# Modulated transformer block: causal attention, then a top-two mixture of experts

A Trainium2 kernel in Tile, and a series of changes to it. Each change is traced through the code, then its result is given.

The prologue computes the modulation, normalizes batch 0 and builds its queries, keys and values. The main loop then runs 16 units of four heads each: TensorE forms scores, ScalarE exponentiates them, and VectorE takes the row maxima of the next unit. Those maxima are written by `max_rows` into one row per head of `qTs`, so that the score matmul itself carries the softmax shift. Other work (normalization, projections, gating, routing) is cut into closures that wait in the queues `todo`, `gates`, `soon`, `choices` and `sends` and are popped step by step; a final loop runs the expert blocks after the first two. Tracked dependencies between tiles, in the order in which the code issues accesses, place the semaphores.

## The inputs

The reference program's inputs, by name, type and shape:

~~~text
L0_attn_x: float32 [4, 1024, 256]
L0_attn_W_qkv: float32 [768, 256]
L0_attn_b_qkv: float32 [768]
L0_attn_W_o: float32 [256, 256]
L0_attn_b_o: float32 [256]
L0_ffn_gate_w: float32 [256, 8]
L0_ffn_w1: float32 [8, 256, 512]
L0_ffn_w2: float32 [8, 512, 256]
L0_c: float32 [4, 256]
L0_wmod: float32 [256, 1536]
~~~

## The kernel

This version passes the check below. Parts that the changes do not touch are left out, as marked.

~~~python
from collections import deque
from contextlib import ExitStack
import concourse.bass as bass
import concourse.tile as tile
from concourse import mybir
from concourse.masks import make_identity
from concourse._compat import with_exitstack
F32 = mybir.dt.float32
I32 = mybir.dt.int32
BF16 = mybir.dt.bfloat16
AF = mybir.ActivationFunctionType
ALU = mybir.AluOpType
AX = mybir.AxisListType
PSUM = bass.MemoryType.PSUM
DRAM = bass.MemoryType.DRAM
P = 128
D = 256
NDC = D // P
H = 16
DH = D // H
HW = 32
NQD = H * HW // P
E = 8
FF = 512
NFC = FF // P
BLK = 256
RW = D + 3
EPS = 1e-5
MASKED = -(2.0**127)
SCALE = 1.0 / DH**0.5
def layer_norm_pieces(nc, pool, x_b, eps, tag):
    nt = x_b.shape[1]
    mv = pool.tile([P, nt, 2], F32, tag=f"mv{tag}", name=f"mv{tag}")
    rs = pool.tile([P, nt], F32, tag=f"rs{tag}", name=f"rs{tag}")
    def stats(t):
        st = pool.tile([P, 6], F32, tag=f"st{tag}", name=f"st{tag}")
        nc.vector.bn_stats(st, x_b[:, t, :])
        nc.vector.bn_aggr(mv[:, t, :], st)
    def inverse():
        ve = pool.tile([P, nt], F32, tag=f"ve{tag}", name=f"ve{tag}")
# ... lines 41 to 43 left out
        nw = pool.tile([P, nt], F32, tag=f"nw{tag}", name=f"nw{tag}")
# ... lines 45 to 49 left out
def normalized(nc, pool, x_b, mv, rs, half, tag):
    xn = pool.tile([P, 4, D], F32, tag=f"xn{tag}", name=f"xn{tag}")
    for i in range(4):
        t = 4 * half + i
        nc.vector.tensor_scalar(
            xn[:, i, :], x_b[:, t, :], mv[:, t, 0:1], rs[:, t : t + 1], ALU.subtract, ALU.mult
        )
    return xn
def transposed(nc, ps, xn, dc, ident, out, scale, bias):
    for i in range(4):
        nc.tensor.transpose(ps[:, i * P : (i + 1) * P], xn[:, i, dc * P : (dc + 1) * P], ident)
    nc.scalar.activation(out, ps, AF.Identity, bias=bias, scale=scale)
# ... lines 62 to 79 left out
):
    nc = tc.nc
    B, T, _ = x.shape
    NT = T // P
    NH = T // 512
    NTOK = B * T
    HALF = BLK // 2
    NHALF = E + 1
    NFULL = ((2 * NTOK - E) // HALF + E - NHALF) // 2
    NB = NFULL + NHALF
    EARLY = -(-(2 * (NTOK - T) - E * (BLK - 1)) // BLK)
    ROWS = NTOK + BLK
    JUNK = E * ROWS
    const = ctx.enter_context(tc.tile_pool(name="const", bufs=1))
    xpool = ctx.enter_context(tc.tile_pool(name="xpool", bufs=1))
    dram = ctx.enter_context(tc.tile_pool(name="dram", bufs=1, space=DRAM))
    slots = dram.tile([JUNK + BLK, RW], F32, name="slots")
    blank = dram.tile([BLK, RW], F32, name="blank")
    mods = dram.tile([B, 4, D], F32, name="mods")
    def ctile(shape, name, dtype=F32):
        return const.tile(shape, dtype, tag=name, name=name)
    xs = [xpool.tile([P, NT, D], F32, tag=f"x{b}", name=f"x{b}") for b in range(B)]
# ... lines 102 to 138 left out
    def counted(pattern, name, base=0, channel=0):
        shape = [P, *(n for _, n in pattern)]
        i = ctile(shape, name + "_i", I32)
        nc.gpsimd.iota(i, pattern=pattern, base=base, channel_multiplier=channel)
        f = ctile(shape, name)
        nc.gpsimd.tensor_copy(f, i)
        return i, f
# ... lines 146 to 165 left out
    rp = ctx.enter_context(tc.tile_pool(name="rp", bufs=1))
    def tmp(name, shape, dtype=F32):
        return rp.tile(shape, dtype, tag=name, name=name)
    def apart(inst, group, others, reason):
        for o in others:
            tc.declare_no_dep(inst, group=o, reason=reason)
        tc.add_to_no_dep_group(group, inst)
    def in_order(inst):
        tc.keep_in_program_order(inst)
    def route_pieces(b, misc):
        route = {}
        def begin():
            route["md"] = tmp("md", [P, 2, D])
            for k in range(2):
                nc.sync.dma_start(out=route["md"][:, k, :], in_=mods[b, 2 + k, :].partition_broadcast(P))
            route["ln"], route["ln_pieces"] = layer_norm_pieces(nc, rp, xs[b], eps, "b")
        def ln(*ks):
            for k in ks:
                route["ln_pieces"][k]()
# ... lines 185 to 214 left out
        def compare():
            lg = route["lg"]
            other = lg.unsqueeze(2).to_broadcast([P, NT, E, E])
            own = lg.unsqueeze(3).to_broadcast([P, NT, E, E])
            route["gt"], route["eq"] = tmp("gt", [P, NT, E, E]), tmp("eq", [P, NT, E, E])
            in_order(nc.vector.tensor_tensor(route["gt"], other, own, ALU.is_gt))
            nc.vector.tensor_tensor(route["eq"], other, own, ALU.is_equal)
        def count():
            gt, eq = route["gt"], route["eq"]
            in_order(nc.vector.tensor_tensor(eq, eq, lower.unsqueeze(1).to_broadcast([P, NT, E, E]), ALU.mult))
            nc.vector.tensor_tensor(gt, gt, eq, ALU.add)
        def ranks():
            route["rank"] = tmp("rank", [P, NT, E])
            in_order(nc.vector.tensor_reduce(route["rank"], route["gt"], AX.X, ALU.add))
            route["sels"], route["tops"] = [None] * 2, [None] * 2
            select(0)
        def select(k):
            route["sels"][k] = s = tmp(f"sel{k}", [P, NT, E])
            in_order(nc.vector.tensor_scalar(s, route["rank"], float(k), None, ALU.is_equal))
            pr = tmp("pr", [P, NT, E])
            nc.vector.tensor_tensor(pr, s, route["lg"], ALU.mult)
            route["tops"][k] = top = tmp(f"top{k}", [P, NT])
            nc.vector.tensor_reduce(top, pr, AX.X, ALU.add)
        def second():
            select(1)
            tops = route["tops"]
            route["ex"] = ex = tmp("ex", [P, NT])
            nc.vector.tensor_tensor(ex, tops[1], tops[0], ALU.subtract)
            nc.scalar.activation(ex, ex, AF.Exp)
        def shares():
            ex, wa = route["ex"], tmp("wa", [P, NT])
            in_order(nc.vector.tensor_scalar(wa, ex, 1.0, None, ALU.add))
            nc.vector.reciprocal(top_w[:, b, 0, :], wa)
            nc.vector.tensor_tensor(top_w[:, b, 1, :], top_w[:, b, 0, :], ex, ALU.mult)
            route["both"] = tmp("both", [P, NT, E])
            nc.vector.tensor_tensor(route["both"], route["sels"][0], route["sels"][1], ALU.add)
        def sums():
            if b > 0:
                in_order(nc.vector.tensor_copy(cumt[:, 0, :], cumt[:, NT, :]))
            for t in range(NT):
                nc.vector.tensor_tensor(cumt[:, t + 1, :], cumt[:, t, :], route["both"][:, t, :], ALU.add)
# ... lines 256 to 292 left out
    def piece_of(words):
        calls = []
        for w in words:
            if callable(w):
                calls.append((w, []))
            else:
                calls[-1][1].append(w)
        return lambda: [f(*a) for f, a in calls]
    def counts(misc):
        ps = misc()[:, 0:E]
        nc.tensor.matmul(ps, ones, cumt[:, NT, :], start=True, stop=True)
        count = tmp("count", [P, E])
        nc.vector.tensor_copy(count, ps)
        return count
    def n_blocks(count, least, name):
        n = NTOK // BLK
        first = tmp("first_n", [P, n])
        nc.vector.tensor_scalar(first, steps, float(least), None, ALU.add)
        more = tmp("more", [P, E, n])
        nc.vector.tensor_tensor(
# ... lines 313 to 317 left out
    def ends_of(nb):
        ends = tmp("ends", [P, E, E])
        nc.vector.tensor_tensor(ends, nb.unsqueeze(1).to_broadcast([P, E, E]), upto, ALU.mult)
        end = tmp("end", [P, E])
        nc.vector.tensor_reduce(end, ends, AX.X, ALU.add)
        return end
    def fill_table(table, nb, end, skip, size=BLK):
# ... lines 325 to 334 left out
        nc.vector.tensor_tensor(width, width, nb, ALU.add)
        nc.vector.tensor_tensor(past, past, width.unsqueeze(1).to_broadcast([P, n, E]), ALU.mult)
        nc.vector.tensor_reduce(first, past, AX.X, ALU.add)
        nc.vector.scalar_tensor_tensor(first, blocks[:, 0:n], skip[:, 0:1], first, ALU.add, ALU.subtract)
        nc.vector.tensor_scalar(first, first, float(size), None, ALU.mult)
        nc.vector.tensor_scalar(live, expert, float(E), None, ALU.is_lt)
        nc.vector.tensor_tensor(first, first, live, ALU.mult)
        nc.vector.scalar_tensor_tensor(first, expert, float(ROWS), first, ALU.mult, ALU.add)
        nc.vector.tensor_scalar(expert, expert, float(E - 1), None, ALU.min)
        nc.vector.tensor_copy(table[:, 0, :], expert)
        nc.vector.tensor_copy(table[:, 1, :], first)
    def fitting(out, nb, end, n):
        ahead = tmp("ahead", [P, E])
        nc.vector.tensor_tensor(ahead, end, nb, ALU.subtract)
        nc.vector.tensor_scalar(ahead, ahead, -1.0, float(n), ALU.mult, ALU.add)
        nc.vector.tensor_scalar(ahead, ahead, 0.0, None, ALU.max)
        nc.vector.tensor_tensor(out[:, 0:E], ahead, nb, ALU.min)
    def early_pieces(misc):
        route = {}
        def ends():
            route["full"] = n_blocks(counts(misc), BLK, "full")
            route["end"] = ends_of(route["full"])
        def table():
            nc.vector.memset(taken, 0.0)
            fill_table(tables[0], route["full"], route["end"], taken)
        def rest():
            fitting(taken, route["full"], route["end"], EARLY)
            nc.vector.tensor_copy(taken[:, E : E + 1], taken[:, E - 1 : E])
        return [ends, table, rest]
    def late_pieces(misc):
# ... lines 365 to 376 left out
        def halves():
            nc.vector.tensor_tensor(taken2[:, 0:E], taken2[:, 0:E], taken[:, 0:E], ALU.add)
            nc.vector.tensor_scalar(taken2[:, 0:E], taken2[:, 0:E], 2.0, None, ALU.mult)
            nc.vector.tensor_copy(taken2[:, E : E + 1], taken2[:, E - 1 : E])
            nb = route["nb"]
# ... lines 382 to 393 left out
    NJ = BLK // P
# ... lines 395 to 399 left out
    def number(i, k, top, engine):
        table, at = tables[grid[i][0]], grid[i][1]
        return nc.values_load(
            table[0:1, k, at : at + 1], engines=[engine], min_val=0, max_val=top,
            skip_runtime_bounds_check_because="the table is made on the chip",
        )
    def fetch_rows(i, xb):
        r = number(i, 1, JUNK, mybir.EngineType.SP)
        got = nc.sync.dma_start(
            out=xb, in_=slots[bass.ds(r, P * xb.shape[1]), :].rearrange("(p j) d -> p j d", p=P)
        ).ins
        if i < EARLY:
            apart(got, "early", ("last", "blanks"), "a full block has no later tokens and no blanks")
    def load_weights(i, wa, wb):
        e = number(i, 0, E - 1, mybir.EngineType.SP)
        nc.sync.dma_start(out=wa, in_=w1[bass.ds(e, 1)].rearrange("a (c p) f -> p (a c) f", p=P))
        nc.sync.dma_start(out=wb, in_=w2[bass.ds(e, 1)].rearrange("a (c p) d -> p (a c) d", p=P))
        return wa, wb
    def gates_of(xb, share, gs):
# ... lines 419 to 421 left out
        )
        nc.vector.tensor_tensor(share, share, xb[:, :, D + 1 : D + 2].to_broadcast([P, nj, B]), ALU.mult)
        for j in range(nj):
            nc.vector.tensor_scalar(gs[:, j, :], gb[:, 0, :], share[:, j, 0:1], None, ALU.mult)
            for b in range(1, B):
                nc.vector.scalar_tensor_tensor(
                    gs[:, j, :], gb[:, b, :], share[:, j, b : b + 1], gs[:, j, :], ALU.mult, ALU.add
                )
        return gs
    def turned(xb, ps, xt):
        for dc in range(NDC):
            for j in range(xb.shape[1]):
                nc.tensor.transpose(ps[:, dc, j * P : (j + 1) * P], xb[:, j, dc * P : (dc + 1) * P], ident)
        nc.vector.tensor_copy(xt, ps)
        return xt
# ... lines 437 to 450 left out
    def answered(i, xb, hs, w, gs, ps, y):
# ... lines 452 to 458 left out
        for j in range(nj):
            nc.vector.tensor_tensor(y[:, j, :], ps[:, j, :], gs[:, j, :], ALU.mult)
            added = nc.gpsimd.indirect_dma_start(
                out=out_rows, out_offset=bass.IndirectOffsetOnAxis(ap=xb[:, j, D : D + 1].bitcast(I32), axis=0),
                in_=y[:, j, :], in_offset=None, bounds_check=NTOK - 1, oob_is_err=False, compute_op=ALU.add,
            ).ins
            others = (f"block{i}", "begun last") if i < FIRST else (f"block{i}",)
            apart(added, f"block{i}", others, "a token is once at most in a block, and early ones have none of the last batch")
    FIRST = 2
    with ExitStack() as actx:
        def pool(name, bufs, **kw):
            return actx.enter_context(tc.tile_pool(name=name, bufs=bufs, **kw))
# ... lines 471 to 480 left out
        dnp = actx.enter_context(tc.tile_pool(name="dnp", bufs=3, space=DRAM))
        ps_sc = pool("ps_sc", 7, space=PSUM)
        ps_av = pool("ps_av", 1, space=PSUM)
        def atile(shape, name):
            return apool.tile(shape, F32, tag=name, name=name)
        def load(ap_in, shape, name, eng=nc.sync):
            t = atile(shape, name)
            eng.dma_start(out=t, in_=ap_in)
            return t
        nc.scalar.dma_start(out=sc, in_=cT.rearrange("(c p) b -> p c b", p=P))
        wm = [[pp.tile([P, 512], F32, tag="pt", name="wm") for _ in range(NDC)] for _ in range(3)]
        def load_modulation(n, eng):
            for dc in range(NDC):
                eng.dma_start(out=wm[n][dc], in_=wmod[dc * P : (dc + 1) * P, 512 * n : 512 * (n + 1)])
        load_modulation(0, nc.scalar)
        padded = []
        for name, w in (("qc", wq), ("kc", wk)):
            padded.append(qkc.tile([P, T], F32, tag=name, name="padded").rearrange("p (c h w) -> p c h w", c=NDC, w=HW))
            nc.sync.dma_start(out=padded[-1], in_=w.rearrange("(c p) (h w) -> p c h w", p=P, w=HW))
        bq_s, bk_s = atile([P, 2], "bq_s"), atile([P, 2], "bk_s")
        for src, dst in ((bq, bq_s), (bk, bk_s)):
            for a in range(2):
                nc.sync.dma_start(
# ... lines 504 to 519 left out
        NU = B * NQD
        vaug = [None] * 2
        vaug[B % 2] = atile([P, NT, H, HW], f"vaug{B % 2}")
        qTs, kTs = [None] * 3, [None] * 3
        for i in ((NU - 3) % 3, (NU - 2) % 3):
            qTs[i], kTs[i] = atile([P, T], f"qT{i}"), atile([P, T], f"kT{i}")
        vaug[(B - 1) % 2] = atile([P, NT, H, HW], f"vaug{(B - 1) % 2}")
        i = (NU - 1) % 3
        qTs[i], kTs[i] = atile([P, T], f"qT{i}"), atile([P, T], f"kT{i}")
        for i in range(3):
            nc.gpsimd.memset(qTs[i], 0.0)
            nc.scalar.copy(kTs[i], extra.to_broadcast([P, T]))
            if i < 2:
                nc.gpsimd.tensor_copy(
                    (wq_s, wk_s)[i].rearrange("p c (h d) -> p c h d", d=DH), padded[i][:, :, :, 0:DH]
                )
        for v in vaug:
            nc.gpsimd.memset(v[:, :, :, DH:HW], 1.0)
        zrows = dnp.tile([4, T], F32, tag="zrows", name="zrows")
        nc.sync.dma_start(out=zrows, in_=qTs[0][0:4, :])
        unused = atile([P, 512], "unused")
        st = {}
        def bank(name):
            return ps_sc.tile([P, 512], F32, tag="sc", name=name)
        def misc():
            return bank("ps_mi")
        def modulate():
# ... lines 547 to 554 left out
            nc.vector.tensor_copy(modT, ps)
            nc.vector.tensor_scalar(scale1[:, 0:2, :], modT[:, 2:4, :], 1.0, None, ALU.add)
        def modulate_rest():
            def tile():
                return ocp.tile([P, T], F32, tag="oc", name="mod")[0:B].rearrange("b (i d) -> b i d", d=D)
# ... lines 560 to 565 left out
            g = rest[:, 0:4:3, :]
            nc.vector.tensor_scalar(sg, g, 0.0, 2.0, ALU.is_ge, ALU.mult)
            nc.vector.scalar_tensor_tensor(g, g, -1.0, g, ALU.mult, ALU.max)
            nc.vector.tensor_scalar(g, g, 0.25, None, ALU.max)
            nc.vector.scalar_tensor_tensor(rows[:, 0:2, :], sg, -1.0, g, ALU.add, ALU.mult)
            nc.vector.tensor_scalar(rows[:, 2, :], rest[:, 2, :], 1.0, None, ALU.add)
            nc.vector.tensor_copy(rows[:, 3, :], rest[:, 1, :])
            nc.sync.dma_start(out=mods, in_=rows)
        def blank_rows():
            fill = ocp.tile([P, T], F32, tag="oc", name="fill")[:, 0 : BLK // P * RW]
            fill = fill.rearrange("p (j d) -> p j d", d=RW)
            nc.gpsimd.memset(fill, 0.0)
            nc.gpsimd.iota(
                fill[:, :, D].bitcast(I32), pattern=[[0, BLK // P]], base=NTOK, channel_multiplier=0
            )
            for rows in (blank, slots[JUNK : JUNK + BLK, :]):
                nc.sync.dma_start(out=rows.rearrange("(p j) d -> p j d", p=P), in_=fill)
        def ln_pieces(b):
            def begin():
                st["ln", b], pieces = layer_norm_pieces(nc, small, xs[b], eps, "a")
                for f in pieces:
                    f()
                st["hT", b] = htp.tile([P, NDC, T], F32, tag="hT", name="hT")
            def piece(half, dc):
                def run():
                    if dc == 0:
                        st["xn", b] = normalized(nc, xnp, xs[b], *st["ln", b], half, "a")
                    transposed(
                        nc, misc(), st["xn", b], dc, ident,
                        st["hT", b][:, dc, half * 512 : (half + 1) * 512],
                        scale1[:, dc, b : b + 1], modT[:, dc, b : b + 1],
                    )
                return run
            out = [piece(h, dc) for h in range(NH) for dc in range(NDC)]
            return [lambda f=out[0]: (begin(), f())] + out[1:]
        def v_pieces(b):
            def piece(t):
                def run():
                    ps = misc()
                    for dc in range(NDC):
                        nc.tensor.matmul(
                            ps[:, 0:D], st["hT", b][:, dc, t * P : (t + 1) * P], wv_s[:, dc, :],
                            start=(dc == 0), stop=(dc == NDC - 1),
                        )
                    nc.vector.tensor_tensor(
                        vaug[b % 2][:, t, :, 0:DH],
                        ps[:, 0:D].rearrange("p (h d) -> p h d", d=DH),
                        bv_s.rearrange("p (h d) -> p h d", d=DH),
                        ALU.add,
                    )
                return run
            return [piece(t) for t in range(NT)]
        def qk_pieces(b, c):
            def piece(which, part):
                def run():
                    if part == 0:
                        st[which, b, c] = qkc.tile([P, T], F32, tag=which, name=which)
                    w = wq_s if which == "qc" else wk_s
                    cols = slice(part * 256, (part + 1) * 256)
                    ps = misc()[:, 0:256]
                    for dc in range(NDC):
                        nc.tensor.matmul(
                            ps, w[:, dc, c * P : (c + 1) * P], st["hT", b][:, dc, cols],
                            start=(dc == 0), stop=(dc == NDC - 1),
                        )
                    bias, scale = (bq_s, SCALE) if which == "qc" else (bk_s, 1.0)
                    nc.scalar.activation(
                        st[which, b, c][:, cols], ps, AF.Identity, bias=bias[:, c : c + 1], scale=scale
                    )
                return run
            return [piece(w, part) for part in range(T // 256) for w in ("qc", "kc")]
        def spread(u):
            def run():
                b, qd = divmod(u, NQD)
                nc.sync.dma_start(out=qTs[u % 3][DH : P : HW, :], in_=zrows)
                for src, dst in ((st["qc", b, qd // 2], qTs[u % 3]), (st["kc", b, qd // 2], kTs[u % 3])):
                    for j in range(4):
                        r = 64 * (qd % 2) + DH * j
                        nc.sync.dma_start(out=dst[HW * j : HW * j + DH, :], in_=src[r : r + DH, :])
            return run
        m_steps = (
            [(3 - i, 0) for i in range(4)] + [(4 + i, 0) for i in range(4)] + [(7 - i, 1) for i in range(4)]
        )
        def m_step(u, i, j):
            qt, kb = m_steps[i]
            half = qt // 4
            last = kb == half
            n = (qt % 4 + 1) * P if last else 512
            ps = bank("ps_max")
            r = HW * j
            nc.tensor.matmul(
                ps[:, 0:n], qTs[u % 3][r : r + HW, qt * P : (qt + 1) * P],
                kTs[u % 3][r : r + HW, kb * 512 : kb * 512 + n], start=True, stop=True,
            )
            if not last:
                if ("mf", u) not in st:
                    st["mf", u] = mxp.tile([P, 4, 4], F32, tag="mf", name="mf")
                nc.vector.tensor_reduce(st["mf", u][:, j, qt - 4 : qt - 3], ps, AX.X, ALU.max)
                return
            if ("mx", u, half) not in st:
                st["mx", u, half] = mxp.tile([P, 4, 4], F32, tag="mx", name="mx")
            nc.vector.tensor_tensor_reduce(
                out=unused[:, 0:n], in0=ps[:, 0:n], in1=cmask[:, 512 - n : 512], scale=1.0,
                scalar=st["mf", u][:, j, qt - 4 : qt - 3] if kb else MASKED, op0=ALU.add, op1=ALU.max,
                accum_out=st["mx", u, half][:, j, qt % 4 : qt % 4 + 1],
            )
        def max_rows(u, half):
            def run():
                ps = misc()[0:16, 0:P]
                nc.tensor.transpose(ps, st["mx", u, half].rearrange("p j i -> p (j i)"), ident)
                rows = mxp.tile([16, P], F32, tag="rows", name="rows")
                nc.scalar.copy(rows, ps)
                nc.sync.dma_start(
                    out=qTs[u % 3][DH : P : HW, half * 512 : (half + 1) * 512], in_=rows
                )
            return run
        def m_alone(u, i):
            qt, kb = m_steps[i]
            half = qt // 4
            last = kb == half
            n = (qt % 4 + 1) * P if last else 512
            kind = ("mx", u, half) if last else ("mf", u)
            if kind not in st:
                st[kind] = mxp.tile([P, 4, 4], F32, tag=kind[0], name=kind[0])
            pss = []
            for j in range(4):
                pss.append(bank("ps_max"))
                r = HW * j
                nc.tensor.matmul(
                    pss[j][:, 0:n], qTs[u % 3][r : r + HW, qt * P : (qt + 1) * P],
                    kTs[u % 3][r : r + HW, kb * 512 : kb * 512 + n], start=True, stop=not last,
                )
            if last:
                for ps in pss:
                    nc.tensor.matmul(ps[:, n - P : n], unit, qmask, start=False, stop=True)
            for j, ps in enumerate(pss):
                nc.vector.tensor_reduce(st[kind][:, j, qt % 4 : qt % 4 + 1], ps[:, 0:n], AX.X, ALU.max)
        s_steps = [(qb, kt) for qb in range(NH) for kt in range(4 * qb + 4)]
        def s_step(u, i, j):
            qb, kt = s_steps[i]
            r0 = max(0, kt - 4 * qb) * P
            n = 512 - r0
            ps = bank("ps_s")
            r = HW * j
            nc.tensor.matmul(
                ps[:, 0:n], kTs[u % 3][r : r + HW, kt * P : (kt + 1) * P],
                qTs[u % 3][r : r + HW, qb * 512 + r0 : (qb + 1) * 512], start=True, stop=kt < 4 * qb,
            )
            return ps
        def weigh(i, scores, tiled):
            qb, kt = s_steps[i]
            n = 512 - max(0, kt - 4 * qb) * P
            if kt >= 4 * qb:
                w = HW if tiled else P
                for ps in scores:
                    for k in range(0, P, w):
                        nc.tensor.matmul(ps[k : k + w, 0:P], qmask[:, k : k + w], unit, start=False, stop=True)
            return [exponential(ps, n) for ps in scores]
        def exponential(ps, n):
            pt = pp.tile([P, 512], F32, tag="pt", name="pt")
            nc.scalar.activation(pt[:, 0:n], ps[:, 0:n], AF.Exp)
            return pt
        def av_step(u, i, pts):
            b, qd = divmod(u, NQD)
            qb, kt = s_steps[i]
            r0 = max(0, kt - 4 * qb) * P
            if kt == 0:
                st["av"] = ps_av.tile([P, 512], F32, tag="av", name="av")
            av = st["av"]
            for j in range(4):
                nc.tensor.matmul(
                    av[HW * j : HW * (j + 1), r0:512], vaug[b % 2][:, kt, 4 * qd + j, :],
                    pts[j][:, 0 : 512 - r0], start=(kt == 0), stop=(kt == 4 * qb + 3),
                )
            if kt < 4 * qb + 3:
                return []
            cols = slice(qb * 512, (qb + 1) * 512)
            ot = nrm.tile([P, 512], F32, tag="ot", name="ot")
            nc.scalar.copy(ot, av)
            if ("oc", b, qd // 2) not in st:
                st["oc", b, qd // 2] = ocp.tile([P, T], F32, tag="oc", name="oc")
            oc = st["oc", b, qd // 2]
            at = 64 * (qd % 2)
            sums = nrm.tile([P, 16], F32, tag="sums", name="sums")
            nc.sync.dma_start(out=sums, in_=ot[DH : P : HW, :])
# ... lines 751 to 753 left out
            def invert():
                in_order(nc.vector.reciprocal(sums, sums))
                inv = dnp.tile([4, 512], F32, tag="inv", name="inv")
                nc.sync.dma_start(out=inv.rearrange("j (c i) -> (j c) i", i=16), in_=sums)
                rec = nrm.tile([P, 512], F32, tag="rec", name="rec")
# ... lines 759 to 762 left out
            def divide():
                rec = st.pop(("rec", u, qb))
                nc.gpsimd.tensor_tensor(
                    oc[at : at + 64, cols], oc[at : at + 64, cols], rec[at : at + 64, :], ALU.mult
                )
            return [invert, divide]
        def gate_pieces(b):
            def load():
                st["ga"] = ga = wgp.tile([P, D], F32, tag="ga", name="ga")
                nc.sync.dma_start(out=ga, in_=mods[b, 0, :].partition_broadcast(P))
            def gate_bias():
                in_order(nc.vector.tensor_tensor(st["ga"], bo_s, st["ga"], ALU.mult))
            def add(t):
                in_order(nc.vector.tensor_tensor(xs[b][:, t, :], xs[b][:, t, :], st["ga"], ALU.add))
            def weigh():
                st["wg", b] = wgp.tile([P, 2, D], F32, tag="wg", name="wg")
                nc.gpsimd.tensor_tensor(
                    st["wg", b], wo_s, st["ga"].unsqueeze(1).to_broadcast([P, 2, D]), ALU.mult
                )
            return [load, gate_bias] + [lambda t=t: add(t) for t in range(NT)], [load, weigh]
        def wo_pieces(b):
            def piece(t):
                def run():
                    ps = misc()
                    for c in range(2):
                        nc.tensor.matmul(
                            ps[:, 0:D], st["oc", b, c][:, t * P : (t + 1) * P], st["wg", b][:, c, :],
                            start=(c == 0), stop=(c == 1),
                        )
                    nc.vector.tensor_tensor(xs[b][:, t, :], xs[b][:, t, :], ps[:, 0:D], ALU.add)
                    if t % 4 == 3:
                        at = slice(t - 3, t + 1)
                        begun = nc.sync.dma_start(out=out_view[b, :, at, :], in_=xs[b][:, at, :]).ins
                        if b < B - 1:
                            apart(begun, "begun", ("begun",), "each token is written once")
                        else:
                            others = "begun", "begun last", *(f"block{i}" for i in range(FIRST))
                            apart(begun, "begun last", others, "the first blocks have no tokens of the last batch")
                return run
            return [piece(t) for t in range(NT)]
        first = [{} for _ in range(FIRST)]
        def first_pieces():
            def load(i):
                w = xs[1 + i].rearrange("p t d -> p (t d)")
                kc = qkc.tile([P, T], F32, tag="kc", name="kc")
                xb = kc[:, 0 : NJ * RW].rearrange("p (j d) -> p j d", d=RW)
                fetch_rows(i, xb)
                half = NDC * FF
                wa, wb = load_weights(
                    i, w[:, 0:half].rearrange("p (c f) -> p c f", f=FF),
                    w[:, half : 2 * half].rearrange("p (c d) -> p c d", d=D),
                )
                first[i].update(xb=xb, wa=wa, wb=wb)
            def prepare(i):
                if i == 0:
                    h = st["first hs"] = htp.tile([P, NDC, T], F32, tag="hT", name="hT")
                    for k in range(FIRST):
                        first[k]["hs"] = h[:, k, :].rearrange("p (c n) -> p c n", n=BLK)
                    for name in ("xt", "y"):
                        qc = qkc.tile([P, T], F32, tag="qc", name="qc")
                        for k in range(FIRST):
                            first[k][name] = qc[:, 512 * k : 512 * (k + 1)].rearrange("p (a n) -> p a n", n=BLK)
                f = first[i]
                share = mxp.tile([P, 4, 4], F32, tag="mf", name="mf")[:, 0:NJ, 0:B]
                gs = xs[0][:, B + NJ * i : B + NJ * (i + 1), :]
                f["xt"] = turned(f["xb"], misc().rearrange("p (c n) -> p c n", n=BLK), f["xt"])
                f["gs"] = gates_of(f["xb"], share, gs)
            def loads():
                for i in range(FIRST):
                    load(i)
            return [*early_pieces(misc), loads, lambda: None] + [lambda i=i: prepare(i) for i in range(FIRST)]
        def first_hidden(i):
            f = first[i]
            hidden(f["xt"], f["wa"], misc, f["hs"])
        def first_answer(i):
            f = first[i]
            ps = misc().rearrange("p (j d) -> p j d", d=D)
            answered(i, f["xb"], f["hs"], f["wb"], f["gs"], ps, f["y"])
        todo = deque()
        soon = deque()
        gates, choices, sends = deque(), deque(), deque()
        pending = None
        step = 0
        def finish(av):
            for k, f in enumerate(av_step(*av)):
                soon.append((step + 3 + 2 * k, f))
        modulate()
        ln0, keys0 = ln_pieces(0), qk_pieces(0, 0)
        for f in ln0:
            f()
        nc.gpsimd.tensor_scalar(bq_s, bq_s, SCALE, None, ALU.mult)
        for f in keys0 + [spread(0), modulate_rest] + qk_pieces(0, 1) + [spread(1)]:
            f()
        values = deque(v_pieces(0))
        for i in range(4):
            m_alone(0, i)
        values.popleft()()
        max_rows(0, 0)()
        for i in range(4, 8):
            m_alone(0, i)
            while len(values) > 7 - i:
                values.popleft()()
        blank_rows()
        st["rest"] = ln_pieces(1) + qk_pieces(1, 0), v_pieces(1) + qk_pieces(1, 1)
        todo.extend(st["rest"][0][:10])
        gates.extend(gate_pieces(0)[0])
        def four_heads(u, i):
            pts = weigh(i, [s_step(u, i, j) for j in range(4)], True)
            if pending is not None:
                finish(pending)
            return u, i, pts
        for i in range(8, 12):
            m_alone(0, i)
            pending = four_heads(0, i - 8)
        nc.vector.tensor_tensor(st["mx", 0, 1], st["mx", 0, 1], st["mf", 0], ALU.max)
        max_rows(0, 1)()
        for i in range(4):
            m_alone(1, i)
            todo.popleft()()
        todo.appendleft(max_rows(1, 0))
        step = 4
        for u in range(NU):
            b, qd = divmod(u, NQD)
            if u + 2 < NU:
                spread(u + 2)()
            if u > 0 and qd == 0 and b + 1 < B:
                st["rest"] = ln_pieces(b + 1) + qk_pieces(b + 1, 0), v_pieces(b + 1) + qk_pieces(b + 1, 1)
            if b + 1 < B:
                one, two = st["rest"]
                if u > 0:
                    todo.extend((one[:10], one[10:], two[:10], two[10:])[qd])
            if qd == 1 and 0 < b < B - 1:
                todo.extend(wo_pieces(b - 1))
            if qd == 0:
                biases, weights = gate_pieces(b)
                if u > 0:
                    gates.extend(biases)
            if qd == 2 and b < B - 1:
                gates.extend(weights)
            if u == NU - 2:
                for k in range(B):
                    nc.sync.dma_start(out=gb[:, k, :], in_=mods[k, 1, :].partition_broadcast(P))
            if qd == 2 and 0 < b < B - 1:
                choices, sends = map(deque, route_pieces(b - 1, misc))
            for i in range(4 if u == 0 else 0, len(s_steps)):
                if (b, qd, i) == (B - 1, 0, 7):
                    todo.extend(wo_pieces(b - 1))
                if (b, qd, i) == (B - 1, 0, 8):
                    choices, last = map(deque, route_pieces(b - 1, misc))
                if (b, qd, i) == (B - 1, 1, 2):
                    sends = last
                    ends, table, rest, *loads = first_pieces()
                    for k, f in enumerate((ends, table, rest)):
                        sends[k] = lambda f=f, send=sends[k]: (send(), f())
                    sends.extend(loads)
                if (b, qd, i) == (B - 1, 1, 4):
                    gates.extend(weights)
                pts, scores = [], []
                if u + 1 == NU:
                    pending = four_heads(u, i)
                for j in range(4 if u + 1 < NU else 0):
                    scores.append(s_step(u, i, j))
                    m_step(u + 1, i, (j + 2) % 4)
                    if j % 2:
                        pts.extend(weigh(i, scores[j - 1 :], j == 1))
                    if j == 1 and pending is not None:
                        finish(pending)
                if u + 1 < NU:
                    pending = u, i, pts
                    if m_steps[i] == (4, 0) and u > 0:
                        todo.appendleft(max_rows(u + 1, 0))
                if gates:
                    gates.popleft()()
                while soon and soon[0][0] <= step:
                    soon.popleft()[1]()
                for _ in range(2 if (b, qd) == (B - 1, 0) else 1):
                    if todo:
                        todo.popleft()()
                early = b == B - 1 and (qd, i) < (1, 2)
                sending = early or not choices
                for _ in range(2 - i % 2 if b == B - 1 and not early else 1):
                    if choices and not (early and len(choices) < 19):
                        choices.popleft()()
                if sends and sending:
                    sends.popleft()()
                step += 1
            while b + 1 < B and len(todo) > 1:
                todo.popleft()()
            if u + 1 < NU:
                todo.appendleft(max_rows(u + 1, 1))
        finish(pending)
        late = wo_pieces(B - 1)
        for f in late[: NT // 2]:
            f()
        first_hidden(0)
        invert, divide = (f for _, f in soon)
        invert()
        first_hidden(1)
        first_answer(0)
        divide()
# ... lines 963 to 965 left out
    with ExitStack() as ectx:
        def pool(name, bufs, **kw):
            return ectx.enter_context(tc.tile_pool(name=name, bufs=bufs, **kw))
        AHEAD = 3
        LOADED = FIRST + E
# ... lines 971 to 980 left out
        w1_s = kept.tile([P, E, NDC, FF], F32, name="w1_s")
        w2_s = kept.tile([P, E, NFC, D], F32, name="w2_s")
        def misc():
            return ps_x.tile([P, 512], F32, tag="x", name="ps_r")
        def size(i):
            return HALF if grid[i][0] == 2 else BLK
        def fetch(i):
            xb = xbp.tile([P, NJ, RW], F32, tag="xb", name="xb")[:, 0 : size(i) // P]
            fetch_rows(i, xb)
            if i < LOADED:
                return xb, *load_weights(i, *weights())
            return xb, lambda: number(i, 0, E - 1, mybir.EngineType.Activation), None
        def weights():
            wa = wp.tile([P, NDC, FF], F32, tag="wa", name="wa")
            return wa, wp.tile([P, NFC, D], F32, tag="wb", name="wb")
        def copied(number):
            e = number()
            wa, wb = weights()
            nc.scalar.copy(wa, w1_s[:, bass.ds(e, 1)].rearrange("p a c f -> p (a c) f"))
            nc.scalar.copy(wb, w2_s[:, bass.ds(e, 1)].rearrange("p a c d -> p (a c) d"))
            return wa, wb
        choices, sends = route_pieces(B - 1, misc)
        threes = [choices[k : k + 3] for k in range(0, len(choices), 3)]
        sends = deque([lambda fs=fs: [f() for f in fs] for fs in threes] + sends + late_pieces(misc))
        sends.extend(lambda e=e: blanks(e) for e in range(0, E, 2))
        def send_on():
            if sends:
                sends.popleft()()
        fetched = deque(fetch(i) for i in range(FIRST, FIRST + AHEAD))
        ready, last = None, None
        for i in range(FIRST, NB + 2):
            if i == EARLY - AHEAD:
                while sends:
                    sends.popleft()()
            if i < NB:
                xb, wa, wb = fetched.popleft()
                if i >= LOADED:
                    wa, wb = copied(wa)
                n, nj = size(i), size(i) // P
                xt = turned(
                    xb, ps_x.tile([P, NDC, BLK], F32, tag="x", name="ps_x")[:, :, 0:n],
                    xtp.tile([P, NDC, BLK], F32, tag="xt", name="xt")[:, :, 0:n],
                )
                gs = gates_of(
                    xb, gp.tile([P, NJ, B], F32, tag="share", name="share")[:, 0:nj],
                    gp.tile([P, NJ, D], F32, tag="gs", name="gs"),
# ... lines 1027 to 1035 left out
            if ready is not None and i <= NB:
                xt1, xb1, wa1, wb1, gs1 = ready
                hs = hidden(
                    xt1, wa1, lambda: ps_h.tile([P, 512], F32, tag="h", name="ps_h"),
                    hp.tile([P, NFC, BLK], F32, tag="hs", name="hs")[:, :, 0 : xt1.shape[2]],
                )
            send_on()
            if last is not None:
                answered(
                    *last, ps_y.tile([P, NJ, D], F32, tag="y", name="ps_y"),
                    yp.tile([P, NJ, D], F32, tag="y", name="y"),
                )
            if i < FIRST + 5:
                send_on()
            last = (i, xb1, hs, wb1, gs1) if ready is not None and i <= NB else None
            ready = new
def kernel(**inputs):
# ... lines 1053 to 1056 left out
    def by_head(m):
        padded = np.zeros((H, HW, m.shape[1]), m.dtype)
        padded[:, :DH] = m.reshape(H, DH, -1)
        return padded
    w_qkv, b_qkv = a["attn_W_qkv"], a["attn_b_qkv"][:, None]
    bk = by_head(b_qkv[D : 2 * D])
    bk[:, DH] = 1.0
# ... lines 1064 to 1082 left out
    for name, v in laid.items():
        v = np.ascontiguousarray(v)
        arrays[f"in_{name}_dram"] = v
        args.append(
            nc.dram_tensor(f"in_{name}_dram", v.shape, mybir.dt.from_np(v.dtype), kind="ExternalInput").ap()
        )
    args.append(nc.dram_tensor("out_0_dram", laid["x"].shape, F32, kind="ExternalOutput").ap())
# ... lines 1090 to 1094 left out
~~~

## The check

Each version is built for the chip and then run in the instruction-level simulator with its race detector on. The run must end, and the outputs must be finite and agree with the reference within bounds. A version can fail by a data race (a PSUM bank conflict among them), a semaphore race, a deadlock, NaN or inf, wrong values, a read of memory that it has not written, or a refusal by the build. The simulator fills memory that was never written with NaN and refuses most reads of bytes that still belong to an earlier tile. Tile gives a tile its slot at its first write; tiles of one tag take their slots in the order in which the code first writes them, while other ready work may be reordered; a deadlock over slots is found when the kernel is built.

## Change 1, to the kernel above

~~~diff
--- before.py
+++ after.py
@@ -800,6 +800,15 @@
                             apart(begun, "begun last", others, "the first blocks have no tokens of the last batch")
                 return run
             return [piece(t) for t in range(NT)]
+        for f in (
+            ln_pieces(0) + qk_pieces(0, 0) + [spread(0)] + qk_pieces(0, 1)
+            + [spread(1)] + v_pieces(0)
+        ):
+            f()
+        for i in range(len(m_steps)):
+            for j in range(4):
+                m_step(0, i, j)
+        max_rows(0, 0)()
         first = [{} for _ in range(FIRST)]
         def first_pieces():
             def load(i):
~~~

Directly after `wo_pieces` is defined, and so before the `modulate()` call, the change runs the first batch's normalization, key, query and value pieces, both spreads, all of `m_step(0, i, j)` and `max_rows(0, 0)`. Two things are to be checked: whether `scale1` and `modT` are written before `transposed` reads them, and whether the later prologue finds `qTs[0]` and `st["mx", 0, 0]` in the state it needs.

`transposed` ends in `nc.scalar.activation(out, ps, AF.Identity, bias=bias, scale=scale)`, and `ln_pieces` passes it `scale1[:, dc, b : b + 1]` and `modT[:, dc, b : b + 1]`. `modulate` writes both, `modT` with `nc.vector.tensor_copy(modT, ps)`, and its call stands below the inserted loop. The first inserted entry, piece (half 0, dc 0) of `ln_pieces(0)`, already reaches that activation. A read issued before a write becomes something the write waits for, so the copy into `modT` is held behind the activation, whose bias operand is still unwritten. `scale1` is in the same state in the same instruction.

At the second place, `max_rows(0, 0)` fills rows `DH : P : HW` of `qTs[0]`, but the later `spread(0)` copies `zrows` over them. `st["mx", 0, 0]` stays in `st`, and `m_alone(0, 0)` to `m_alone(0, 3)` rewrite its 16 columns.

On a chip the stray values would be overwritten by the later prologue; the simulator refuses the read of unwritten `modT` in the first normalization piece.

Verdict: it reads memory that it has not written, or goes out of bounds.

Result: the version read memory that it had not written, or went out of bounds.

~~~text
RuntimeError: Attempt to read data for sbuf tensor modT_146 (id: 40) accessed memory that's uninitialized
~~~

## Change 2, to the kernel above

~~~diff
--- before.py
+++ after.py
@@ -850,7 +850,7 @@
         ln0, keys0 = ln_pieces(0), qk_pieces(0, 0)
         for f in ln0:
             f()
-        nc.gpsimd.tensor_scalar(bq_s, bq_s, SCALE, None, ALU.mult)
+        nc.vector.tensor_scalar(bq_s, bq_s, SCALE, None, ALU.mult)
         for f in keys0 + [spread(0), modulate_rest] + qk_pieces(0, 1) + [spread(1)]:
             f()
         values = deque(v_pieces(0))
@@ -931,13 +931,13 @@
                     pending = u, i, pts
                     if m_steps[i] == (4, 0) and u > 0:
                         todo.appendleft(max_rows(u + 1, 0))
-                if gates:
-                    gates.popleft()()
                 while soon and soon[0][0] <= step:
                     soon.popleft()[1]()
                 for _ in range(2 if (b, qd) == (B - 1, 0) else 1):
                     if todo:
                         todo.popleft()()
+                if gates:
+                    gates.popleft()()
                 early = b == B - 1 and (qd, i) < (1, 2)
                 sending = early or not choices
                 for _ in range(2 - i % 2 if b == B - 1 and not early else 1):
~~~

The change moves the scaling of `bq_s` from `nc.gpsimd` to `nc.vector`, and pops `gates` after `soon` and `todo` in each step instead of before them. Two things are to be checked: whether every `qk_pieces` activation that takes `bq_s` as bias reads it scaled, and whether `st["wg", b]` and the bias added to `xs[b]` are still complete before the pieces that need them.

`bq_s` is scaled by one straight-line statement, after the `ln0` pieces and before `keys0`. Every `qc` activation in `qk_pieces` takes its bias from `bq_s` and is issued after that line, so the tracked read-after-write makes ScalarE wait, whichever engine writes. `SCALE` is 0.25, a power of two, so the product is the same. Each activation reads the bias scaled once.

`gates` stays first-in first-out, one entry per step. Batch 0's ten bias entries leave it in unit 0's eight steps and two of unit 1; those of batches 1 to 3 leave at i 0 to 9 of units 4, 8 and 12. Each `ln_pieces(b)` was issued in an earlier unit or the prologue. `load` and `weigh` leave at i 0 and 1 of units 2, 6 and 10, and i 4 and 5 of unit 13.

The matching `wo_pieces` enter at units 5 and 9, at unit 12 from i 7, and after the loop. Only at unit 12 do both kinds share steps, i 7 to 9: the adds touch `xs[3]`, while `wo_pieces(2)` touches `xs[2]` and `st["wg", 2]`.

Verdict: it passes the check.

Result: the version passed the check.

## Change 3, to the kernel above

~~~diff
--- before.py
+++ after.py
@@ -918,26 +918,27 @@
                 if (b, qd, i) == (B - 1, 1, 4):
                     gates.extend(weights)
                 pts, scores = [], []
-                if u + 1 == NU:
-                    pending = four_heads(u, i)
-                for j in range(4 if u + 1 < NU else 0):
+                together = u + 1 == NU
+                for j in range(4):
                     scores.append(s_step(u, i, j))
-                    m_step(u + 1, i, (j + 2) % 4)
-                    if j % 2:
+                    if u + 1 < NU:
+                        m_step(u + 1, i, (j + 2) % 4)
+                    if together and j == 3:
+                        pts.extend(weigh(i, scores, True))
+                    elif j % 2 and not together:
                         pts.extend(weigh(i, scores[j - 1 :], j == 1))
-                    if j == 1 and pending is not None:
+                    if j == (3 if together else 1) and pending is not None:
                         finish(pending)
-                if u + 1 < NU:
-                    pending = u, i, pts
-                    if m_steps[i] == (4, 0) and u > 0:
-                        todo.appendleft(max_rows(u + 1, 0))
-                if gates:
-                    gates.popleft()()
+                if u + 1 < NU and m_steps[i] == (4, 0):
+                    todo.appendleft(max_rows(u + 1, 0))
+                pending = u, i, pts
                 while soon and soon[0][0] <= step:
                     soon.popleft()[1]()
                 for _ in range(2 if (b, qd) == (B - 1, 0) else 1):
                     if todo:
                         todo.popleft()()
+                if gates:
+                    gates.popleft()()
                 early = b == B - 1 and (qd, i) < (1, 2)
                 sending = early or not choices
                 for _ in range(2 - i % 2 if b == B - 1 and not early else 1):
~~~

The change merges the last unit's `four_heads` path into the common loop, queues `max_rows(u + 1, 0)` for unit 0 as well, and pops `gates` after `soon` and `todo`. Two things are to be checked: whether `st["mx", 1, 0]` is still held and unchanged at every `max_rows(1, 0)` run, and whether the last unit's `weigh`, `finish` and `pending` keep the order `four_heads` gave.

`m_alone(1, 0)` to `m_alone(1, 3)` fill `st["mx", 1, 0]`. Unit 0's loop begins at i 4 with one `max_rows(1, 0)` at the front of `todo`; the added `appendleft` puts a second before it, and they run at i 4 and i 5. In between, `m_step(1, i, j)` writes `st["mf", 1]`, and the next tile of tag `mx`, `st["mx", 1, 1]`, is first written at i 8. Both transposes therefore precede any request for that slot and store the same rows in columns 0 to 511 of `qTs[1]`. The maxima from i 4 on read `qt` 4 to 7, columns 512 upward. `todo` now has eight entries for eight steps.

`four_heads` issues four `s_step` calls, `weigh(..., True)` on all four, then `finish(pending)`. With `together` true, j 0 to 2 only append scores; j 3 appends the fourth, weighs all four tiled and then finishes the old `pending`, which is replaced after the loop. The order is identical. Popping `gates` later within a step keeps their own order, and each batch's gate pieces still run in earlier units than its `wo_pieces`.

Verdict: it passes the check.

Result: the version passed the check.

## Change 4, on top of change 2

~~~diff
--- before.py
+++ after.py
@@ -889,14 +889,12 @@
                 st["rest"] = ln_pieces(b + 1) + qk_pieces(b + 1, 0), v_pieces(b + 1) + qk_pieces(b + 1, 1)
             if b + 1 < B:
                 one, two = st["rest"]
-                if u > 0:
-                    todo.extend((one[:10], one[10:], two[:10], two[10:])[qd])
+                todo.extend((one[:10], one[10:], two[:10], two[10:])[qd])
             if qd == 1 and 0 < b < B - 1:
                 todo.extend(wo_pieces(b - 1))
             if qd == 0:
                 biases, weights = gate_pieces(b)
-                if u > 0:
-                    gates.extend(biases)
+                gates.extend(biases)
             if qd == 2 and b < B - 1:
                 gates.extend(weights)
             if u == NU - 2:
~~~

The change drops the two `u > 0` guards, so unit 0 also extends `todo` with `one[:10]` and `gates` with `biases`. Two things are to be checked: whether each row of `xs[0]` receives the gated bias in `st["ga"]` exactly once, and whether the batch 1 pieces queued at unit 0 can get their `hT`, `qc` and `kc` slots while earlier tiles still have readers.

The prologue puts `gate_pieces(0)[0]` into `gates`: `load`, `gate_bias` and eight `add(t)`. Unit 0 now appends `biases`, ten more such entries for the same batch. One entry leaves per step, eight in unit 0 and twelve in unit 1, so all twenty run before `weights` enter at unit 2. Each `load` refetches `mods[0, 0, :]`, each `gate_bias` multiplies it by `bo_s`, and `add(t)` accumulates in place into `xs[0][:, t, :]`. Every row gets the gated bias twice.

`st["rest"]` is still the prologue's, so `one[:10]` is queued again behind `max_rows(1, 0)` and six `qk_pieces` entries. The last accesses of the first `hT`, `qc` and `kc` tiles of batch 1 precede the repeats, whose tiles can take the freed slots, and part 3 comes from `one[10:]` in unit 1. `xs[1]` is unchanged, so this place holds.

`ln_pieces(0)` read `xs[0]` before the adds, but `wo_pieces(0)`, from unit 5, adds attention onto the doubled bias and stores it through `out_view[b, :, at, :]`, and routing normalizes the same rows. Batch 0 comes out wrong, though finite.

Verdict: it gives wrong values.

Result: the version gave wrong values.

~~~text
output 0 (4, 1024, 256): relative error 2.752e-02 (under 2e-2 is asked for); farthest at (0, 857, 148): 4.491898059844971 for 3.2417831420898438
~~~
